# A change to a kernel

A Trainium2 kernel in raw Bass. Each change is traced through the code before it is run; then its result is given, and at the end why.

## The inputs

From the reference program:

~~~python
kernel_name = 'mk_seq_postln_d1_jaxref_r4_4f130a'
~~~

The reference program's inputs, by name, type and shape:

~~~text
L0_attn_x: float32 [4, 512, 1024]
L0_attn_wq: float32 [1024, 1024]
L0_attn_wk: float32 [1024, 256]
L0_attn_wv: float32 [1024, 256]
L0_attn_wo: float32 [1024, 1024]
L0_ffn_gate_t: int32 [3584, 1024]
L0_ffn_up_t: int32 [3584, 1024]
L0_ffn_down_t: int32 [1024, 3584]
L0_ffn_gate_s: float32 [3584]
L0_ffn_up_s: float32 [3584]
L0_ffn_down_s: float32 [1024]
~~~

## The kernel

This version passes the check below. Parts that the changes do not touch are left out, as marked.

~~~python
import collections
import itertools
from contextlib import ExitStack
import numpy as np
import concourse.bass as bass
from concourse import mybir
from concourse.alu_op_type import AluOpType as ALU
F32, F16, BF16, I32 = mybir.dt.float32, mybir.dt.float16, mybir.dt.bfloat16, mybir.dt.int32
ACT = mybir.ActivationFunctionType
P = 128
B, S, D = 4, 512, 1024
NH, NKV, HD = 32, 8, 32
REP = NH // NKV
FF = 3584
KD = D // P
NT = S // P
TILES = B * NT
HALF = 512
UH = 8
UNITS = NH // UH
NU = B * UNITS
UG = UH // REP
FC = FF // P
EPS = 1e-5
THETA = 10000.0
STK = 3 * HD
MROWS = 2
STKM = STK + MROWS
X_UP, W_UP = 2.0 ** 6, 2.0 ** 8
PROJ_DOWN = 1.0 / (X_UP * W_UP)
QK_UP = 2.0 ** 4
ATT_UP = 2.0 ** 6
OUT_DOWN = 1.0 / (ATT_UP * W_UP)
SCORE_DOWN = 1.0 / QK_UP ** 2
MAX_ONE = QK_UP ** 2
X1_UP = 2.0 ** 8
HID_BOUND = float(D) ** 2 / 2.0 ** 13
MASKED = -1.0e30
ROW_HEADS = (4, 2, 1, 1)
ROW_USES = [(i, h) for i in range(NT) for h in range(0, UH, ROW_HEADS[i])]
OUT_SLOTS = (4, 5, 7, 8, 9, 11, 12, 13, 14, 14, 15, 15)
NROW = len(ROW_USES)
KEY_HEADS = (1, 1, 2, 4)
KEY_USES = [(G, j, h) for G in range(UG) for j in reversed(range(NT)) for h in range(0, REP, KEY_HEADS[j])]
NKEY = len(KEY_USES)
SLOT = 46.0
HOP = .15
LANDS = 1.9
FIRST_MOVES, PAGE_MOVES, FORM_MOVES, TURN_MOVES, FORMS_MOVE = 1.3, 1.85, .95, 1.31, 3.3
HELD = 1e9
PROJ_US = {"q": 2.62, "kv": 5.2, "out": 5.2}
QS = 3
NNAT = 2
FIRST = (("x", 0, 0), ("wq", 0, 0), ("wq", 0, 1), ("x", 0, 1), ("wkv", 0, 0), ("wkv", 0, 1), ("wkv", 0, 2), ("wkv", 0, 3), ("x", 0, 2), ("x", 0, 3), ("wq", 1, 0), ("wq", 1, 1))
NFIRST = len(FIRST)
PE, SC, VE, PO, SY = "PE", "ACT", "DVE", "POOL", "SP"
PASSES = 2
PT = TILES // PASSES
PAIRS = PT // 2
NF = FC // 2
ROUNDS = PASSES * NF
USES = 2 * ROUNDS
ND = 6
PLAIN = 2 * (ND - 1)
DOWN_ROUNDS = [list(range(p * NF + 2 * d, p * NF + (2 * d + 2 if d < ND - 1 else NF))) for p in range(PASSES) for d in range(ND)]
DOWN_OF = {r: q for q, rounds in enumerate(DOWN_ROUNDS) for r in rounds}
A_FORMS = {"A11": 0, "A12": 1, "S3": 2, "A22": 3, "S1": 4, "S2": 5, "S4": 6}
B_FORMS = {"B11": 0, "B21": 1, "T1": 2, "T2": 3, "B22": 4, "T3": 5, "T4": 6}
PRODUCTS = [("P", False, "A11", "B11"), ("Y", False, "A12", "B21"), ("Z", False, "S1", "T1"), ("P", True, "S2", "T2"),
            ("Z", True, "S4", "B22"), ("P", True, "S3", "T3"), ("P", True, "A22", "T4")]
NPR = len(PRODUCTS)
def bank_set(use):
    return 2 if use in (1, 3) else use % 2
PRODUCT_ORDER = [(use, i) for use in range(USES) for i in range(NPR)]
for use in range(USES - 1):
    if use != 2 * NF - 1:
        at = PRODUCT_ORDER.index((use, NPR - 1))
        PRODUCT_ORDER[at:at + 2] = reversed(PRODUCT_ORDER[at:at + 2])
PRODUCT_N = {which: n + 1 for n, which in enumerate(PRODUCT_ORDER)}
BLOCKS = [(0, 0), (0, 1), (1, 1), (1, 0)]
DOWN_PRODUCTS = [(False, "A11", "B11", (0, 0)), (False, "S1", "T1", (1, 1)), (True, "S2", "T2", (0, 1)), (True, "S4", "B22", (0, 1)),
                 (True, "S3", "T3", (1, 1)), (False, "A12", "B21", (0, 0)), (True, "A22", "T4", (1, 0))]
DOWN_B = {"B11": 0, "T3": 1, "B21": 2, "B22": 3, "T1": 4, "T2": 5, "T4": 6}
DOWN_MADE = ["T1", "T3", "T2", "T4"]
HID_FORMS = ["A11", "S3", "A22", "S1", "S2", "A12", "S4"]
HID_MADE = ["S3", "S1", "S2", "S4"]
HID_PLAIN = ["A11", "A21", "A22", "A12"]
DOWNS = [(q, m) for q in range(PASSES * ND) for m in range(PAIRS * NPR if ND <= q < PASSES * ND - 1 else 2 * PT)]
LAST_DOWN = (PASSES * ND - 1, 2 * PT)
DOWNS.append(LAST_DOWN)
DOWN_N = {which: n for n, which in enumerate(DOWNS)}
def plain(n):
    return n < NF or n % NF >= PLAIN
def hid_forms(n):
    return HID_PLAIN if plain(n) else HID_FORMS
HID_BASE = [sum(len(hid_forms(r)) for r in range(n)) for n in range(ROUNDS + 1)]
def down_block(q, m):
    if plain(DOWN_ROUNDS[q][0]):
        return divmod(min(m, 2 * PT - 1), 2)
    pair, i = divmod(m, NPR)
    odd, half = DOWN_PRODUCTS[i][3]
    return 2 * pair + odd, half
def down_cols(q, m):
    h = down_block(q, m)[1]
    if q < LAST_DOWN[0] or m < 2 * PT - 1:
        return slice(h * HALF, (h + 1) * HALF)
    quarter = HALF // 2
    return slice(D - quarter, D) if m == 2 * PT else slice(D - 2 * quarter, D - quarter)
def down_before(q, m):
    earlier = [w for w in DOWNS[:DOWN_N[q, m]] if w[0] // ND == q // ND and down_block(*w) == down_block(q, m)]
    return earlier[-1] if earlier else None
DOWN_BEFORE = {which: down_before(*which) for which in DOWNS}
DOWN_LAST = {q: (q, m) for q, m in DOWNS}
def done_with(q, i):
    return [w for w in DOWNS if w[0] == q and down_block(*w)[0] == i][-1]
def room_after(n):
    p, r = divmod(n, NF)
    if p == 0:
        return DOWN_OF[r - 4] if r > 3 else None
    return DOWN_OF[p * NF + min(r - 3, PLAIN - 1)] if r > 2 else p * ND - 1
MADE = ["B11", "B21", "B22", "T1", "T3", "T2", "T4"]
FORM_LOADS = [(p, product[3], pair) for p in range(PASSES) for product in PRODUCTS for pair in range(PAIRS)]
FLIGHT = 3
FORM_RANK = 1.4
class Waits:
    def __init__(self, engine):
        self.engine, self.passed = engine, {}
    def wait_ge(self, sem, n):
        if n > self.passed.get(id(sem), 0):
            self.passed[id(sem)] = n
            self.engine.wait_ge(sem, n)
class Plan:
    def __init__(self):
        self.pieces, self.order, self.norms = {}, {e: [] for e in (PE, SC, VE, PO, SY)}, []
    def put(self, engine, rank, us, *name, after=(), takes=None, frees=None, lands=HOP, moves=0.0):
        assert name not in self.pieces, name
        self.pieces[name] = (engine, rank, us, after, takes, frees, lands, moves)
# ... lines 138 to 188 left out
    def nth(self, engine, *kinds):
        chosen = [(k, w) for k, w in self.order[engine] if k in kinds]
        return {(k, *w): i + 1 for i, (k, w) in enumerate(chosen)}
def attention_plan(plan):
    put = plan.put
    def units(u):
        return u // UNITS, u % UNITS
    ranks = {w: -200.0 + n for n, w in enumerate(FIRST)}
    for g in range(2, UNITS):
        for half in range(2):
            ranks["wq", g, half] = SLOT * (g - 3) + 5 * half
    for b in range(1, B):
        for t in range(NT):
# ... lines 202 to 208 left out
        before = n - 2 if n >= NFIRST + 2 else NFIRST - 1 if what == "wo" else -1
# ... lines 210 to 321 left out
def att_late(tile):
    return tile in (TILES - 3, TILES - 1)
def att_before(tile):
    earlier = [t for t in range(tile) if att_late(t) == att_late(tile)]
    return earlier[-1] if earlier else None
# ... lines 327 to 343 left out
        before = (pair, MADE[n - 1]) if n else (pair - 1, MADE[-1])
# ... lines 345 to 354 left out
def stats_free(plan, n):
    return [("norm", plan.norms[n - 2])] if n > 1 else []
def normed(plan, row, after, end):
    put = plan.put
    put(VE, end, .7, "norm_stats", row, after=after + ([("norm_stats", plan.norms[-1])] if plan.norms else []))
    if row < 2 * TILES - 1:
        put(PO, end + 1, 2.6, "newton", row, after=[("norm_stats", row)])
    put(SC, end + 4, 1.1, "norm", row, after=[("newton" if row < 2 * TILES - 1 else "norm_stats", row)])
    plan.norms.append(row)
def use_before(use):
    return use - 2 if use > 1 and use != 5 else None
def ffn_plan(plan):
# ... lines 367 to 386 left out
    def ended(use, i):
        return ("product", use // 2, use % 2, i)
# ... lines 389 to 455 left out
    for d, (q, m) in enumerate(DOWNS):
        at = down_at[q, m]
        p, part = divmod(q, ND)
# ... lines 459 to 470 left out
        if DOWN_BEFORE[q, m] is None:
            room += outputs if i == 0 else over
            room += [("out_store", tile - PT)] if p else []
        if part < ND - 1:
            put(VE, at + one / (1 if plain(rounds[0]) else 2), .72, "acc", q, m, after=[("down", q, m)] + room)
        else:
            put(VE, at + one, 2.2, "acc", q, m, after=[("down", q, m), ("ds_scale", p), ("add_x1", tile)] + room + stats_free(plan, len(plan.norms)))
        if part == ND - 2 and (q, m) == done_with(q, i):
            put(PO, at + one + 1, 2.4, "scale_row", tile, after=[("acc", q, m), ("ds_scale", p)])
            put(SY, at + one, .4, "last_x1", tile, moves=PAGE_MOVES, after=over + ([("down", *DOWN_LAST[q - 1])] if p else []) + (
                [("add_x1", tile - 1)] if tile else []))
            put(VE, at + one + 5, 1.25, "add_x1", tile, after=[("scale_row", tile), ("last_x1", tile)])
        if h and part == ND - 1 and (q, m) == done_with(q, i):
            normed(plan, TILES + tile, [("acc", q, m)], at + one + 1)
            put(SY, at + one + 8, .4, "out_store", tile, moves=PAGE_MOVES, after=[("norm", TILES + tile)])
# ... lines 486 to 526 left out
def block_kernel(nc, xT, x, wq, wkv, wo, gateT, upT, downT, gate_s, up_s, down_s,
                 rope, causal, identH, identB, out):
    bound_dram = nc.dram_tensor("scale_bounds_spill", [P, 2], F32, kind="Internal").ap()
    x1_dram = nc.dram_tensor("x1_spill", [TILES, P, D], F32, kind="Internal").ap()
    att_dram = nc.dram_tensor("att_spill", [B, NT, P, 2, KD, P], F16, kind="Internal").ap()
    wF_dram = nc.dram_tensor("weight_forms_spill", [2 * NF, P, NPR * HALF], F16, kind="Internal").ap()
    wd_dram = nc.dram_tensor("w_down_spill", [NF, P, 2 * D], F16, kind="Internal").ap()
    xF_dram = nc.dram_tensor("x1_forms_spill", [TILES // 2, NPR, P, 2 * HALF], F16, kind="Internal").ap()
# ... lines 535 to 543 left out
    with ctx:
        def sem(name):
            return ctx.enter_context(nc.semaphore(name))
        def sb(where, name, shape, dt):
            return where.enter_context(nc.sbuf_tensor(name, [P, *shape], dt))
        bank = [ctx.enter_context(nc.psum_tensor(f"bank{i}", [P, HALF], F32)) for i in range(8)]
        TRANS, PV_BANK = 2, [7] * (NU * UG - 1) + [3]
# ... lines 551 to 562 left out
        A = ctx.enter_context(ExitStack())
# ... lines 564 to 587 left out
        first_page = [p_all[:, i * D:(i + 1) * D] for i in range(5)] + [
            wo_p[:, :, :, :].rearrange("p a k c -> p (a k c)").bitcast(F32)[:, i * D:(i + 1) * D] for i in range(NFIRST - 5)]
        p_starts = [REP * sum(S - m * P for m in range(j)) for j in range(NT + 1)]
        p32 = [p_all[:, p_starts[j]:p_starts[j + 1]].rearrange("p (h c) -> p h c", h=REP) for j in range(NT)]
        A.close()
        BB = ctx.enter_context(ExitStack())
        xF = sb(BB, "x1_forms", [PAIRS, NPR, KD * P], F16)
        gate_t = sb(BB, "gate_blocks", [4, HALF], F32)
        w_form = sb(BB, "weight_forms", [4, NPR, HALF], F16)
        w_page = [sb(BB, f"w_page{i}", [D], F32) for i in range(2)]
        att = [att, sb(BB, "att_parts_late", [2, KD, P], F16)]
        up_t = sb(BB, "up_blocks", [3, HALF], F32)
        ring = [sb(BB, f"down_forms{i}", [3 * NPR * HALF], F16) for i in range(3)]
        hid_f = [r[:, 0:2 * NPR * HALF].rearrange("p (f a c) -> p f a c", f=NPR, a=2) for r in ring]
        wd_f = [r[:, 2 * NPR * HALF:3 * NPR * HALF].rearrange("p (f c) -> p f c", f=NPR) for r in ring]
        hid_end, wd_end = 8 * HALF, 12 * HALF
        hid_p = [ring[i][:, at:at + hid_end].rearrange("p (f a c) -> p f a c", f=4, a=2)
                 for i, at in ((0, 0), (1, 0), (2, 0), (0, wd_end))]
        wd_p = [ring[i][:, at:at + 2 * D].rearrange("p (c d) -> p c d", c=2)
                for i, at in ((0, hid_end), (1, hid_end), (2, hid_end), (2, wd_end + 2 * D))]
        ds, x1_row = (ring[1][:, wd_end + 2 * D * i:wd_end + 2 * D * (i + 1)].bitcast(F32) for i in range(2))
        last = ring[2][:, wd_end:wd_end + 2 * D].bitcast(F32)
        acc = sb(BB, "acc", [PT, D], F32)
        s_const, s_tab, s_scale, s_set = sem("const_dma"), sem("rope_dma"), sem("scale_dma"), sem("const_set")
        s_first = [sem(f"first_page_dma{i}") for i in range(NFIRST)]
        s_page = [sem(f"page_dma{i}") for i in range(2)]
        s_hi, s_lo = sem("split_hi"), sem("split_lo")
        s_proj, s_proj_taken, s_v = sem("projected"), sem("projection_taken"), sem("v_copied")
        s_rot, s_add, s_nhi, s_nlo = sem("rotated"), sem("rope_added"), sem("nat_hi"), sem("nat_lo")
        s_stack = [sem(f"stack_dma{i}") for i in range(NNAT)]
        s_sq, s_max, s_part, s_mtr, s_mcopy = (
            sem("score_q"), sem("row_max"), sem("max_part"), sem("max_tr"), sem("max_copied"))
        s_mrow = [sem(f"max_row_dma{n}") for n in range(MROWS)]
        s_sk, s_exp, s_caus, s_pv = sem("score_k"), sem("exp"), sem("causal"), sem("pv")
        s_pre, s_sums = sem("presum"), sem("sums")
        s_scale_att, s_ahi, s_alo = sem("att_scaled"), sem("att_hi"), sem("att_lo")
        s_att = [sem(f"att_store_dma{i}") for i in range(2)]
        s_att_in = [sem(f"att_load_dma{i}") for i in range(2)]
        s_row = [sem(f"row_load_dma{i}") for i in range(2)]
        s_res, s_stat, s_newton, s_norm = sem("residual"), sem("norm_stat"), sem("newton"), sem("normed")
        s_right = sem("last_right_normed")
        s_x1 = [sem(f"x1_store_dma{i}") for i in range(2)]
        s_x1hi, s_x1lo = sem("x1_hi"), sem("x1_lo")
        s_x1f, s_xF = sem("x1_form"), sem("x1_form_store_dma")
        s_xF_in = [[sem(f"x1_form{i}_load_dma{pair}") for pair in range(PAIRS)] for i in range(NPR)]
        s_wpage = [sem(f"w_page_dma{i}") for i in range(2)]
        s_cast, s_wform = sem("w_cast"), sem("w_form")
        s_prod, s_copy, s_blk, s_silu, s_hid = sem("product"), sem("copied"), sem("block_sum"), sem("silu"), sem("hidden")
        s_hform, s_dform = sem("hid_form"), sem("down_form")
        s_wst, s_win = ([sem(f"weight_forms_{what}_dma{i}") for i in range(4)] for what in ("store", "load"))
        s_dst, s_din = [sem(f"w_down_store_dma{i}") for i in range(4)], [sem(f"w_down_load_dma{i}") for i in range(4)]
        s_hhi, s_hlo, s_down, s_acc = sem("hid_hi"), sem("hid_lo"), sem("down"), sem("acc")
        s_bound_out, s_bound_in = sem("bound_store_dma"), sem("bound_load_dma")
        s_bound, s_ds, s_ds_in, s_xrow, s_scaled, s_added = (
            sem("bound"), sem("ds_scaled"), sem("ds_dma"), sem("x1_row_dma"), sem("row_scaled"), sem("x1_added"))
# ... lines 643 to 650 left out
        splits = [w for k, w in plan.order[SY] if k == "page_load"]
        split_n = {w: n for n, w in enumerate(splits)}
        for engine, kind in ((SC, "split_hi"), (VE, "split_lo")):
            assert [w for k, w in plan.order[engine] if k == kind] == splits, kind
# ... lines 655 to 668 left out
        def row_of(tile):
            return page[tile % 2] if tile >= TILES - 2 else row[tile % 2]
        def x1_form_of(pair, form):
            even, odd = row_of(2 * pair), row_of(2 * pair + 1)
            left, right = slice(0, HALF), slice(HALF, D)
            return {"B11": even[:, left], "B21": even[:, right], "B22": odd[:, right], "T1": t1[:, :],
                    "T3": odd[:, left], "T2": t1[:, :], "T4": odd[:, left]}[form]
        def before_form(on, pair, form):
            on.wait_ge(s_norm, norm_n["norm", 2 * pair + (form not in ("B11", "B21"))])
            if form[0] == "T":
                on.wait_ge(s_x1f, form_n["x1_form", pair, form])
        def page_of(n):
            if n < NFIRST:
                return first_page[n], s_first[n], 1
            return page[n % 2][:, :], s_page[n % 2], (n - NFIRST) // 2 + 1
        def parts_of(what, b, j):
            if what == "x":
                return [xT_p[:, a, :, j * P:(j + 1) * P] for a in range(2)]
            if what == "wkv":
                return [wkv_p[:, a, 2 * j:2 * j + 2, :] for a in range(2)]
            if what == "wq":
                return [wq_p[:, a, 4 * j:4 * j + 4, b * UH * HD:(b + 1) * UH * HD] for a in range(2)]
            return [wo_p[:, a, j:j + 1, :] for a in range(2)]
        def source_of(what, b, j):
            if what == "wkv":
                return wkv[j]
            if what == "wo":
                return wo[:, j:j + 1, :]
            return (xT if what == "x" else wq)[b, j]
        def as_parts(what, page):
            return page.rearrange("p (k c) -> p k c", k={"x": KD, "wkv": 2, "wq": 4, "wo": 1}[what])
        hform_n = plan.nth(PO, "hid_form")
        dform_n = plan.nth(VE, "d_form")
        def lo_n(n, form):
            return HID_BASE[n] + hid_forms(n).index(form) + 1
        def place_of(n):
            return n % 4 if n < NF else (1, 2, 0, 3)[n % NF - PLAIN]
        def din_n(n):
            return (n - NF) // 4 + 1
        def hid_of(n, form):
            if plain(n):
                k = HID_PLAIN.index(form)
                return hid_p[place_of(n)][:, k], gate_t[:, k, :]
            made = {"S3": up_t[:, 0, :], "S1": up_t[:, 1, :], "S2": up_t[:, 2, :], "S4": up_t[:, 0, :]}
            return hid_f[n % NF % 3][:, HID_FORMS.index(form)], made[form] if form in made else gate_t[:, HID_PLAIN.index(form), :]
        def place_free(on, n):
            old = room_after(n)
            if old is not None:
                on.wait_ge(s_down, DOWN_N[DOWN_LAST[old]] + 1)
            on.wait_ge(s_last, 2 * PT * (n // NF))
        def key_n(u, G, j, h):
            return u * NKEY + KEY_USES.index((G, j, h))
        def kv_of(u, h):
            return (u % UNITS) * UG + h // REP
        PROJ_LAST_Q = max(n for w, n in proj_n.items() if w[0] != "out") + 1
        def stacked(on, r):
            for i in range(NNAT):
                on.wait_ge(s_stack[i], 16 * ((r - i) // NNAT + 1))
        def scores_over(on):
            on.wait_ge(s_proj, PROJ_LAST_Q)
            on.wait_ge(s_sk, NU * NKEY)
            stacked(on, len(rot_n) - 1)
            for n in range(MROWS):
                on.wait_ge(s_mrow[n], 16 * NU)
# ... lines 733 to 747 left out
        def projections_over(on):
            attention_over(on)
            on.wait_ge(s_proj, len(proj))
        def outputs_over(on):
            projections_over(on)
            on.wait_ge(s_lo, len(splits))
            on.wait_ge(s_xF, 16 * len(made_n))
            for i in range(2):
                on.wait_ge(s_x1[i], 8 * TILES)
                on.wait_ge(s_att[i], 16 * NU * UG)
        def tensor_program(e):
            on = Waits(e)
            def trans_free(key):
                n = trans_n[key]
                if n:
                    kind, which = trans[n - 1]
                    if kind == "max_tr":
                        on.wait_ge(s_mcopy, which[0] + 1)
                    else:
                        on.wait_ge(s_scale_att, 4 * (which[0] * UG + which[1]) + 1)
            tb = bank[TRANS][:, :].bitcast(F16)
            for kind, which in plan.order[PE]:
                if kind == "proj":
                    what, w, part, k = which
                    n = proj_n[which[:3]]
                    if k == 0 and n > 1:
                        before = proj[n - 2]
                        name = ("residual", before[1], before[2]) if before[0] == "out" else (
                            "rotate", "q" if before[0] == "q" else "k", before[1], before[2])
                        on.wait_ge(s_proj_taken, taken[name])
                    rows = slice(part * P, (part + 1) * P)
                    if what == "out":
                        if k == 0:
                            late = att_late(w)
                            on.wait_ge(s_att_in[late], 16 * len([t for t in range(w + 1) if att_late(t) == late]))
                        on.wait_ge(s_lo, split_n["wo", 0, k] + 1)
                        dst, cols = bank[n % 2][:, :], slice(part * HALF, (part + 1) * HALF)
                        left, right = att[att_late(w)], wo_p
                        rows = slice(0, P)
                    elif what == "q":
                        b, g = divmod(w, UNITS)
                        on.wait_ge(s_lo, split_n["x", b, part] + 1)
                        on.wait_ge(s_lo, split_n["wq", g, k // 4] + 1)
                        dst, cols = bank[n % 2][:, 0:UH * HD], slice(g * UH * HD, (g + 1) * UH * HD)
                        left, right = xT_p, wq_p
                    else:
                        on.wait_ge(s_lo, split_n["x", w, part] + 1)
                        on.wait_ge(s_lo, split_n["wkv", 0, k // 2] + 1)
                        dst, cols = bank[n % 2][:, :], slice(0, 2 * NKV * HD)
                        left, right = xT_p, wkv_p
                    for m, (a, c) in enumerate(((0, 0), (0, 1), (1, 0))):
                        last = k == KD - 1 and m == 2
                        t = nc.tensor.matmul(dst, left[:, a, k, rows], right[:, c, k, cols],
                                             start=k == 0 and m == 0, stop=last)
                    if last:
                        t.then_inc(s_proj, 1)
                elif kind == "score_q":
                    u, i, h0 = which
                    b, m, n = u // UNITS, row_n[which], (i + 1) * P
                    to = bank[3 + m % 2][:, 0:ROW_HEADS[i] * n].rearrange("p (h c) -> p h c", c=n)
                    on.wait_ge(s_const, 48)
                    stacked(on, max(rot_n["q", u, i], rot_n["k", b, i]))
                    on.wait_ge(s_max, m - 1)
                    for h in range(ROW_HEADS[i]):
                        nc.tensor.matmul(to[:, h, :], qT[0:STK, u % QS, h0 + h, i * P:n],
                                         kT[0:STK, b % 2, kv_of(u, h0 + h), 0:n], start=h == 0, stop=False,
                                         skip_group_check=True)
                    nc.tensor.matmul(to[:, :, i * P:n], idB[:, :], cmask[:, :].unsqueeze(1).broadcast_to([P, ROW_HEADS[i], P]),
                                     start=False, stop=True, skip_group_check=True).then_inc(s_sq, 1)
                elif kind == "max_tr":
# ... lines 818 to 825 left out
                elif kind == "score_k":
                    u, G, j, h0 = which
                    b, lo, m, n = u // UNITS, j * P, key_n(*which), S - j * P
                    to = bank[5 + m % 2][:, 0:KEY_HEADS[j] * n].rearrange("p (h c) -> p h c", c=n)
                    on.wait_ge(s_set, 2)
# ... lines 831 to 834 left out
                    heads = slice(G * REP + h0, G * REP + h0 + KEY_HEADS[j])
                    nc.tensor.matmul(to, kT[0:STKM, b % 2, (u % UNITS) * UG + G, lo:lo + P],
                                     qT[0:STKM, u % QS, heads, lo:S], start=True, stop=True).then_inc(s_sk, 1)
                elif kind == "pv":
                    u, G, j = which
                    b, lo, q = u // UNITS, j * P, u * UG + G
                    value = v32[:, b % 2, j, ((u % UNITS) * UG + G) * HD:((u % UNITS) * UG + G + 1) * HD]
                    on.wait_ge(s_caus, key_n(u, G, j, REP - KEY_HEADS[j]) + 1)
# ... lines 843 to 847 left out
                    for h in range(REP):
                        t = nc.tensor.matmul(bank[PV_BANK[q]][h * HD:(h + 1) * HD, lo:S], value, p32[j][:, h, :],
                                             start=j == NT - 1, stop=j == 0, tile_position=(0, h * HD),
                                             skip_group_check=True)
# ... lines 852 to 932 left out
                                on.wait_ge(s_dform, dform_n["d_form", r, b_form])
                            else:
                                on.wait_ge(s_din[(r - NF) % 4], 16 * din_n(r))
                            for a in range(2):
                                t = nc.tensor.matmul(to[:, :], hid_f[r % NF % 3][:, HID_FORMS.index(a_form), a, pair * P:(pair + 1) * P],
                                                     wd_f[r % NF % 3][:, DOWN_B[b_form], :], start=not added and r == rounds[0] and a == 0,
                                                     stop=r == rounds[-1] and a == 1, skip_group_check=True)
                    t.then_inc(s_down, 1)
        def scalar_program(e):
            on = Waits(e)
            e.dma_start(tab[:, :, :, :], rope).then_inc(s_tab, 16)
            for kind, which in plan.order[SC]:
                if kind == "split_hi":
                    n = split_n[which]
                    if n == NFIRST - 2:
                        e.dma_start(idH[:, :], identH).then_inc(s_const, 16)
                        e.dma_start(idB[:, :], identB).then_inc(s_const, 16)
                        e.dma_start(cmask[:, :], causal).then_inc(s_const, 16)
                    elif n == NFIRST + 2:
                        e.dma_start(sg[:, :], gate_s).then_inc(s_scale, 16)
                        e.dma_start(su[:, :], up_s).then_inc(s_scale, 16)
                    src, arrived, times = page_of(n)
                    on.wait_ge(arrived, 16 * times)
                    if which[0] == "wo":
                        on.wait_ge(s_lo, NFIRST)
                    if which[0] == "x" and which[1]:
                        on.wait_ge(s_proj, proj_n["q", which[1] * UNITS - 1, which[2]] + 1)
                    nc.scalar.activation(parts_of(*which)[0], as_parts(which[0], src), ACT.Copy,
                                         scale=X_UP if which[0] == "x" else W_UP).then_inc(s_hi, 1)
                elif kind == "v_copy":
                    b, t = which
                    n, nk = proj_n["kv", b, t], NKV * HD
                    on.wait_ge(s_proj, n + 1)
                    on.wait_ge(s_pv, (b - 1) * UNITS * UG * NT)
                    nc.scalar.activation(v32[:, b % 2, t, :], bank[n % 2][:, nk:2 * nk], ACT.Copy,
                                         scale=PROJ_DOWN).then_inc(s_v, 1)
                elif kind == "nat_hi":
                    r = rot_n[which]
                    on.wait_ge(s_add, r + 1)
                    on.wait_ge(s_set, 2)
                    on.wait_ge(s_stack[r % NNAT], 16 * (r // NNAT))
                    rows = nat[:, r % NNAT, :, 0:STK].rearrange("p h (f c) -> p h f c", f=3)
                    fields = slice(0, 3, 2) if which[0] == "k" else slice(0, 2)
                    ta = ropeA[:, r % NNAT, :].rearrange("p (h c) -> p h c", h=UH)
                    nc.scalar.activation(rows[:, :, fields, :], ta.unsqueeze(2).broadcast_to([P, UH, 2, HD]),
                                         ACT.Copy).then_inc(s_nhi, 1)
                elif kind == "exp":
                    u, G, j, h0 = which
                    m, q, heads, n = key_n(*which), u * UG + G, KEY_HEADS[j], S - j * P
                    on.wait_ge(s_sk, m + 1)
                    if q == 0:
                        on.wait_ge(s_lo, NFIRST)
                    on.wait_ge(s_pv, q * NT - j)
                    if j < 2:
                        on.wait_ge(s_sums, q)
                    else:
                        on.wait_ge(s_pre, 2 * q - (j - 2))
                    nc.scalar.activation(p32[j][:, h0:h0 + heads, :], bank[5 + m % 2][:, 0:heads * n].rearrange(
                        "p (h c) -> p h c", c=n), ACT.Exp, scale=SCORE_DOWN).then_inc(s_exp, 1)
                elif kind == "att_hi":
                    u, G = which
                    q = u * UG + G
                    on.wait_ge(s_scale_att, 4 * (q + 1))
                    on.wait_ge(s_att[q % 2], 32 * (q // 2))
                    nc.scalar.activation(att_s[q % 2][:, 0, :], over_sum[:, :], ACT.Copy,
                                         scale=ATT_UP).then_inc(s_ahi, 1)
                elif kind == "x1_hi":
                    before_form(on, *which)
                    on.wait_ge(s_xF, 16 * made_n[which])
                    nc.scalar.activation(x1_p[:, 0, :], x1_form_of(*which), ACT.Copy, scale=X1_UP).then_inc(s_x1hi, 1)
                elif kind == "norm":
                    n = ln_n[which[0]]
# ... lines 1005 to 1007 left out
                    if which[0] == 2 * TILES - 1:
                        to = to[:, 0:HALF]
                    nc.scalar.activation(to, to, ACT.Identity, bias=rstd[:, slot, 2:3], scale=rstd[:, slot, 1:2]).then_inc(s_norm, 1)
                elif kind == "w_cast":
                    n, (w, r, c) = w_n[which], which
# ... lines 1013 to 1020 left out
                    else:
# ... lines 1022 to 1024 left out
                        to = wd_p[place_of(r)][:, c, :]
                    nc.scalar.activation(to, w_page[n % 2][:, :].bitcast(I32), ACT.Copy).then_inc(s_cast, 1)
                elif kind == "copy":
                    n, w, i = which
# ... lines 1029 to 1037 left out
                    elif n:
# ... lines 1039 to 1041 left out
                        else:
                            on.wait_ge(s_hlo, HID_BASE[n])
                    nc.scalar.activation(to, strassen[bank_set(use)][("Y", "Z", "P")[i]][:, :], ACT.Copy).then_inc(s_copy, 1)
                elif kind == "silu":
                    n, k = which
# ... lines 1047 to 1050 left out
                    else:
                        on.wait_ge(s_prod, PRODUCT_N[2 * n, NPR - 1])
                        on.wait_ge(s_hlo, HID_BASE[n])
                    src = gate_t[:, k, :] if k < 3 else strassen[bank_set(2 * n)]["P"][:, :]
                    nc.scalar.activation(gate_t[:, k, :], src, ACT.Silu,
                                         scale=sg[:, 2 * (n % NF) + r:2 * (n % NF) + r + 1]).then_inc(s_silu, 1)
                elif kind == "hid_hi":
                    n, form = which
                    to, made = hid_of(n, form)
                    if form in HID_MADE:
                        on.wait_ge(s_hform, hform_n["hid_form", n, form])
                    else:
                        on.wait_ge(s_hid, 4 * n + HID_PLAIN.index(form) + 1)
                    if n > 1:
                        projections_over(on)
                    place_free(on, n)
                    nc.scalar.activation(to[:, 0, :], made, ACT.Copy).then_inc(s_hhi, 1)
        def vector_program(e):
            on = Waits(e)
            def half_stats(row, h, src):
                n = ln_n[row]
                on.wait_ge(s_norm, n - 1)
                nc.vector.bn_stats(stats[:, n % 2, h, :], src).then_inc(s_half, 1)
            for kind, which in plan.order[VE]:
                if kind == "split_lo":
                    n = split_n[which]
                    src, arrived, times = page_of(n)
                    hi, lo = parts_of(*which)
                    on.wait_ge(arrived, 16 * times)
                    on.wait_ge(s_hi, n + 1)
                    nc.vector.scalar_tensor_tensor(lo, as_parts(which[0], src), X_UP if which[0] == "x" else W_UP, hi,
                                                   ALU.mult, ALU.subtract).then_inc(s_lo, 1)
                elif kind == "rotate":
                    what, w, t = which
                    r, kin = rot_n[which], int(what == "k")
                    n = proj_n["kv" if kin else "q", w, t]
                    on.wait_ge(s_proj, n + 1)
                    if kin:
                        on.wait_ge(s_v, v_n[w, t])
                    on.wait_ge(s_tab, 16)
                    on.wait_ge(s_nhi, r + 1 - NNAT)
                    on.wait_ge(s_nlo, r + 1 - NNAT)
                    on.wait_ge(s_add, r - 1)
                    src = bank[n % 2][:, 0:UH * HD].rearrange("p (h c) -> p h c", h=UH)
                    ta = ropeA[:, r % NNAT, :].rearrange("p (h c) -> p h c", h=UH)
                    tb = ropeB[:, r % 2, :].rearrange("p (h c) -> p h c", h=UH)
                    q = HD // 2
                    def tabled(m, lo, hi):
                        return tab[:, t:t + 1, 2 * kin + m, lo:hi].broadcast_to([P, UH, hi - lo])
                    nc.vector.tensor_tensor(ta, src, tabled(0, 0, HD), ALU.mult)
                    nc.vector.tensor_tensor(tb[:, :, 0:q], src[:, :, q:HD], tabled(1, 0, q), ALU.mult)
                    nc.vector.tensor_tensor(tb[:, :, q:HD], src[:, :, 0:q], tabled(1, q, HD), ALU.mult).then_inc(s_proj_taken, 1)
                elif kind == "nat_lo":
                    r = rot_n[which]
                    on.wait_ge(s_add, r + 1)
                    on.wait_ge(s_nhi, r + 1)
                    rows = nat[:, r % NNAT, :, 0:STK].rearrange("p h (f c) -> p h f c", f=3)
                    ta = ropeA[:, r % NNAT, :].rearrange("p (h c) -> p h c", h=UH)
                    nc.vector.tensor_tensor(rows[:, :, 1 if which[0] == "k" else 2, :], ta, rows[:, :, 0, :],
                                            ALU.subtract).then_inc(s_nlo, 1)
                elif kind == "row_max":
                    u, i, h0 = which
# ... lines 1113 to 1118 left out
                elif kind == "max_parts":
                    u = which[0]
                    on.wait_ge(s_max, NROW * (u + 1))
                    on.wait_ge(s_mtr, u)
                    nc.vector.tensor_scalar(m_p[:, :, 0, :], mx[:, u % 2], -SCORE_DOWN, None, ALU.mult).then_inc(s_part, 1)
                    on.wait_ge(s_part, 2 * u + 1)
                    nc.vector.scalar_tensor_tensor(m_p[:, :, 1, :], mx[:, u % 2], -SCORE_DOWN, m_p[:, :, 0, :],
                                                   ALU.mult, ALU.subtract).then_inc(s_part, 1)
                elif kind == "max_copy":
                    u = which[0]
# ... lines 1129 to 1139 left out
                elif kind == "att_scale":
# ... lines 1141 to 1147 left out
                    on.wait_ge(s_pv, NT * (q + 1))
                    nc.vector.tensor_tensor(over_sum[:, :], bank[PV_BANK[q]][:, :], over_sum[:, :], ALU.mult).then_inc(s_scale_att, 1)
                elif kind == "att_lo":
                    u, G = which
# ... lines 1152 to 1154 left out
                    nc.vector.scalar_tensor_tensor(att_s[q % 2][:, 1, :], over_sum[:, :], ATT_UP, att_s[q % 2][:, 0, :],
                                                   ALU.mult, ALU.subtract).then_inc(s_alo, 1)
                elif kind == "residual":
                    tile, h = which
# ... lines 1159 to 1163 left out
                    nc.vector.scalar_tensor_tensor(r[:, cols], bank[n % 2][:, :], OUT_DOWN, r[:, cols],
                                                   ALU.mult, ALU.add).then_inc(s_proj_taken, 1)
                    on.wait_ge(s_proj_taken, taken["residual", tile, h])
                    half_stats(tile, h, r[:, cols])
                elif kind == "norm_stats":
# ... lines 1169 to 1174 left out
                    on.wait_ge(s_stat, 3 * n + 1)
                    nc.vector.tensor_scalar(v, mv[:, slot, 1:2], EPS, 0.5, ALU.add, ALU.mult).then_inc(s_stat, 1)
                    on.wait_ge(s_stat, 3 * n + 2)
                    nc.vector.tensor_scalar(r.bitcast(I32), v.bitcast(I32), -0.5, float(0x5F3759DF - 2 ** 22 - 2 ** 31),
                                            ALU.mult, ALU.add).then_inc(s_stat, 1)
                    if which[0] != 2 * TILES - 1:
                        continue
# ... lines 1182 to 1184 left out
                    for m in range(3):
                        nc.vector.tensor_scalar(w, r, r, v, ALU.mult, ALU.mult).then_inc(s_newton, 1)
                        on.wait_ge(s_newton, 7 * n + 2 * m + 1)
                        nc.vector.tensor_scalar(r, w, 1.5, r, ALU.subtract, ALU.mult).then_inc(s_newton, 1)
                        on.wait_ge(s_newton, 7 * n + 2 * m + 2)
                    nc.vector.tensor_scalar(w, mv[:, slot, 0:1], r, -1.0, ALU.mult, ALU.mult).then_inc(s_newton, 1)
                    on.wait_ge(s_newton, 7 * n + 7)
                    right = acc[:, PT - 1, HALF:D]
                    nc.vector.tensor_scalar(right, right, r, w, ALU.mult, ALU.add).then_inc(s_right, 1)
                elif kind == "x1_lo":
                    before_form(on, *which)
                    on.wait_ge(s_x1hi, made_n[which] + 1)
                    nc.vector.scalar_tensor_tensor(x1_p[:, 1, :], x1_form_of(*which), X1_UP, x1_p[:, 0, :],
                                                   ALU.mult, ALU.subtract).then_inc(s_x1lo, 1)
                elif kind == "bound":
                    if which[0] == 0:
# ... lines 1201 to 1208 left out
                    on.wait_ge(s_bound, 2)
                    nc.vector.tensor_scalar(sc[:, 4:5], sc[:, 2:3], sc[:, 3:4], HID_BOUND, ALU.mult, ALU.mult).then_inc(s_bound, 1)
                    on.wait_ge(s_bound, 3)
                    nc.vector.tensor_scalar(sc[:, 5:6], sc[:, 4:5], 1e-30, None, ALU.max).then_inc(s_bound, 1)
                    on.wait_ge(s_bound, 4)
                    nc.vector.reciprocal(sc[:, 6:7], sc[:, 5:6]).then_inc(s_bound, 1)
                    on.wait_ge(s_bound, 5)
                    nc.vector.tensor_scalar(sg[:, :], sg[:, :], 1.0 / X1_UP, None, ALU.mult)
                    nc.vector.tensor_scalar(su[:, :], su[:, :], sc[:, 6:7], 1.0 / X1_UP, ALU.mult, ALU.mult).then_inc(s_bound, 1)
                elif kind == "w_form":
                    use, k = which
# ... lines 1220 to 1222 left out
                    on.wait_ge(s_wform, 4 * use + k)
                    to, left, right, op = ((4, 2, 3, ALU.add), (5, 4, 0, ALU.subtract), (6, 1, 5, ALU.subtract),
                                           (2, 0, 2, ALU.subtract))[k]
                    nc.vector.tensor_tensor(form[to], form[left], form[right], op).then_inc(s_wform, 1)
                elif kind == "d_form":
# ... lines 1228 to 1230 left out
                    on.wait_ge(s_dform, dform_n["d_form", n, form] - 1)
                    to, left, right, op = {"T1": (4, 1, 0, ALU.subtract), "T3": (1, 3, 1, ALU.subtract),
                                           "T2": (5, 1, 0, ALU.add), "T4": (6, 2, 5, ALU.subtract)}[form]
                    nc.vector.tensor_tensor(b[:, to, :], b[:, left, :], b[:, right, :], op).then_inc(s_dform, 1)
# ... lines 1235 to 1241 left out
                elif kind == "hidden":
# ... lines 1243 to 1250 left out
                    nc.vector.scalar_tensor_tensor(gate_t[:, k, :], src, su[:, ch:ch + 1], gate_t[:, k, :],
                                                   ALU.mult, ALU.mult).then_inc(s_hid, 1)
                elif kind == "hid_lo":
                    n, form = which
                    to, made = hid_of(n, form)
                    on.wait_ge(s_hhi, lo_n(n, form))
                    nc.vector.tensor_tensor(to[:, 1, :], made, to[:, 0, :], ALU.subtract).then_inc(s_hlo, 1)
                elif kind == "ds_scale":
                    on.wait_ge(s_ds_in, 16 * (which[0] + 1))
                    nc.vector.tensor_scalar(ds, ds, sc[:, 5:6], None, ALU.mult).then_inc(s_ds, 1)
                elif kind == "acc":
                    q, m = which
# ... lines 1263 to 1276 left out
                    else:
                        on.wait_ge(s_ds, p + 1)
                        added = 2 * (p * PT + i) + h + (which == LAST_DOWN)
                        on.wait_ge(s_last, added - 1)
                        nc.vector.tensor_tensor(last[:, cols], got[:, :], ds[:, cols], ALU.mult).then_inc(s_acc, 1)
                        on.wait_ge(s_acc, n + 1)
                        on.wait_ge(s_added, p * PT + i + 1)
# ... lines 1284 to 1295 left out
        def gpsimd_program(e):
# ... lines 1297 to 1300 left out
            for kind, which in plan.order[PO]:
# ... lines 1302 to 1321 left out
                elif kind == "newton":
# ... lines 1323 to 1325 left out
                    for m in range(3):
                        nc.gpsimd.tensor_scalar(w, r, r, v, ALU.mult, ALU.mult).then_inc(s_newton, 1)
                        on.wait_ge(s_newton, 7 * n + 2 * m + 1)
                        nc.gpsimd.tensor_scalar(r, w, 1.5, r, ALU.subtract, ALU.mult).then_inc(s_newton, 1)
                        on.wait_ge(s_newton, 7 * n + 2 * m + 2)
                    nc.gpsimd.tensor_scalar(w, mv[:, n % 2, 0:1], r, -1.0, ALU.mult, ALU.mult).then_inc(s_newton, 1)
                elif kind == "scale_row":
                    tile = which[0]
                    p, i = divmod(tile, PT)
                    on.wait_ge(s_ds, p + 1)
                    on.wait_ge(s_acc, DOWN_N[done_with(p * ND + ND - 2, i)] + 1)
                    nc.gpsimd.tensor_tensor(acc[:, i, :], acc[:, i, :], ds, ALU.mult).then_inc(s_scaled, 1)
                elif kind == "hid_form":
                    n, form = which
# ... lines 1340 to 1342 left out
                    if form == "S3":
                        nc.gpsimd.tensor_tensor(to, gate_t[:, 0, :], gate_t[:, 1, :], ALU.subtract).then_inc(s_hform, 1)
                    elif form == "S1":
                        nc.gpsimd.tensor_tensor(to, gate_t[:, 1, :], gate_t[:, 2, :], ALU.add).then_inc(s_hform, 1)
                    elif form == "S2":
                        on.wait_ge(s_hform, k - 1)
                        nc.gpsimd.tensor_tensor(to, up_t[:, 1, :], gate_t[:, 0, :], ALU.subtract).then_inc(s_hform, 1)
                    else:
                        on.wait_ge(s_hform, k - 1)
                        on.wait_ge(s_hlo, lo_n(n, "S3"))
                        nc.gpsimd.tensor_tensor(to, gate_t[:, 3, :], up_t[:, 2, :], ALU.subtract).then_inc(s_hform, 1)
                elif kind == "x1_form":
                    pair, form = which
# ... lines 1356 to 1360 left out
                    if form == "T1":
                        on.wait_ge(s_x1lo, made_n[pair, "B22"])
                        nc.gpsimd.tensor_tensor(to, odd[:, left], even[:, left], ALU.subtract).then_inc(s_x1f, 1)
                    elif form == "T3":
                        on.wait_ge(s_x1[1], 16 * (pair + 1))
                        nc.gpsimd.tensor_tensor(to, odd[:, right], odd[:, left], ALU.subtract).then_inc(s_x1f, 1)
                    elif form == "T2":
                        on.wait_ge(s_x1lo, made_n[pair, "T1"] + 1)
                        nc.gpsimd.tensor_tensor(to, odd[:, left], even[:, left], ALU.add).then_inc(s_x1f, 1)
                    else:
                        on.wait_ge(s_x1lo, made_n[pair, "T3"] + 1)
                        nc.gpsimd.tensor_tensor(to, even[:, right], t1[:, :], ALU.subtract).then_inc(s_x1f, 1)
        def sync_program(e):
            on = Waits(e)
            for kind, which in plan.order[SY]:
                if kind == "page_load":
                    n = split_n[which]
                    dst, arrived, times = page_of(n)
                    if n >= NFIRST + 2:
                        on.wait_ge(s_hi, n - 1)
                        on.wait_ge(s_lo, n - 1)
                    e.dma_start(as_parts(which[0], dst), source_of(*which)).then_inc(arrived, 16)
                elif kind == "stack":
                    what, w, t = which
# ... lines 1385 to 1423 left out
                elif kind == "row_load":
# ... lines 1425 to 1427 left out
                    if tile >= TILES - 2:
                        on.wait_ge(s_lo, len(splits))
                        on.wait_ge(s_row[tile % 2], 16 * (tile // 2))
                    else:
# ... lines 1432 to 1516 left out
def rope_tables():
    freqs = (np.float32(1.0) / np.float32(THETA) ** (np.arange(0, HD, 2, dtype=np.float32) / np.float32(HD))).astype(np.float32)
    ang = np.outer(np.arange(S, dtype=np.float32), freqs).astype(np.float32).astype(np.float64)
    cos, sin = np.cos(ang), np.sin(ang)
    c, s = np.concatenate([cos, cos], 1), np.concatenate([-sin, sin], 1)
    k = PROJ_DOWN * QK_UP
    q = k / np.sqrt(HD)
    t = np.stack([c * q, s * q, c * k, s * k], 1).astype(np.float32)
    return np.ascontiguousarray(t.reshape(NT, P, 4, HD).transpose(1, 0, 2, 3))
def causal_mask():
    i = np.arange(P)
    return np.where(i[None, :] > i[:, None], MASKED, 0.0).astype(np.float32)
def kernel(**inputs):
# ... lines 1530 to 1534 left out
    def heads_split(w, n):
        return w.reshape(D, n, HD)[:, :, even_odd].reshape(D, n * HD)
    def chunked(w):
        return w.reshape(KD, P, -1).transpose(1, 0, 2)
# ... lines 1539 to 1559 left out
    args = {k: nc.dram_tensor(k, v.shape, mybir.dt.from_np(v.dtype), kind="ExternalInput").ap() for k, v in arrays.items()}
    out = nc.dram_tensor("out", [TILES, P, D], F32, kind="ExternalOutput").ap()
# ... lines 1562 to 1565 left out
~~~

## The check

Each version is built for the chip and then run in the instruction-level simulator with its race detector on. The run must end, and the outputs must be finite and agree with the reference within bounds. A version can fail by a data race, a semaphore race, a deadlock, NaN or inf, wrong values, a read of memory that it has not written, or a refusal by the build. The simulator fills memory that was never written with NaN and refuses most reads of bytes that still belong to an earlier tile.

## Change 1, to the kernel above

~~~diff
--- before.py
+++ after.py
@@ -53,6 +53,7 @@
 NNAT = 2
 FIRST = (("x", 0, 0), ("wq", 0, 0), ("wq", 0, 1), ("x", 0, 1), ("wkv", 0, 0), ("wkv", 0, 1), ("wkv", 0, 2), ("wkv", 0, 3), ("x", 0, 2), ("x", 0, 3), ("wq", 1, 0), ("wq", 1, 1))
 NFIRST = len(FIRST)
+HALVED = 3
 PE, SC, VE, PO, SY = "PE", "ACT", "DVE", "POOL", "SP"
 PASSES = 2
 PT = TILES // PASSES
@@ -612,6 +613,7 @@
         s_first = [sem(f"first_page_dma{i}") for i in range(NFIRST)]
         s_page = [sem(f"page_dma{i}") for i in range(2)]
         s_hi, s_lo = sem("split_hi"), sem("split_lo")
+        s_half_hi, s_half_lo = sem("first_half_hi"), sem("first_half_lo")
         s_proj, s_proj_taken, s_v = sem("projected"), sem("projection_taken"), sem("v_copied")
         s_rot, s_add, s_nhi, s_nlo = sem("rotated"), sem("rope_added"), sem("nat_hi"), sem("nat_lo")
         s_stack = [sem(f"stack_dma{i}") for i in range(NNAT)]
@@ -786,8 +788,15 @@
                         rows = slice(0, P)
                     elif what == "q":
                         b, g = divmod(w, UNITS)
-                        on.wait_ge(s_lo, split_n["x", b, part] + 1)
-                        on.wait_ge(s_lo, split_n["wq", g, k // 4] + 1)
+                        n_x, n_w = split_n["x", b, part], split_n["wq", g, k // 4]
+                        if n_x < HALVED and k < KD // 2:
+                            on.wait_ge(s_half_lo, n_x + 1)
+                        else:
+                            on.wait_ge(s_lo, n_x + 1)
+                        if n_w < HALVED and k % 4 < 2:
+                            on.wait_ge(s_half_lo, n_w + 1)
+                        else:
+                            on.wait_ge(s_lo, n_w + 1)
                         dst, cols = bank[n % 2][:, 0:UH * HD], slice(g * UH * HD, (g + 1) * UH * HD)
                         left, right = xT_p, wq_p
                     else:
@@ -957,8 +966,13 @@
                         on.wait_ge(s_lo, NFIRST)
                     if which[0] == "x" and which[1]:
                         on.wait_ge(s_proj, proj_n["q", which[1] * UNITS - 1, which[2]] + 1)
-                    nc.scalar.activation(parts_of(*which)[0], as_parts(which[0], src), ACT.Copy,
-                                         scale=X_UP if which[0] == "x" else W_UP).then_inc(s_hi, 1)
+                    up = X_UP if which[0] == "x" else W_UP
+                    hi, whole = parts_of(*which)[0], as_parts(which[0], src)
+                    if n < HALVED:
+                        mid = hi.shape[1] // 2
+                        nc.scalar.activation(hi[:, 0:mid], whole[:, 0:mid], ACT.Copy, scale=up).then_inc(s_half_hi, 1)
+                        hi, whole = hi[:, mid:], whole[:, mid:]
+                    nc.scalar.activation(hi, whole, ACT.Copy, scale=up).then_inc(s_hi, 1)
                 elif kind == "v_copy":
                     b, t = which
                     n, nk = proj_n["kv", b, t], NKV * HD
@@ -1077,9 +1091,15 @@
                     src, arrived, times = page_of(n)
                     hi, lo = parts_of(*which)
                     on.wait_ge(arrived, 16 * times)
+                    up, whole = X_UP if which[0] == "x" else W_UP, as_parts(which[0], src)
+                    if n < HALVED:
+                        mid = hi.shape[1] // 2
+                        on.wait_ge(s_half_hi, n + 1)
+                        nc.vector.scalar_tensor_tensor(lo[:, 0:mid], whole[:, 0:mid], up, hi[:, 0:mid],
+                                                       ALU.mult, ALU.subtract).then_inc(s_half_lo, 1)
+                        hi, lo, whole = hi[:, mid:], lo[:, mid:], whole[:, mid:]
                     on.wait_ge(s_hi, n + 1)
-                    nc.vector.scalar_tensor_tensor(lo, as_parts(which[0], src), X_UP if which[0] == "x" else W_UP, hi,
-                                                   ALU.mult, ALU.subtract).then_inc(s_lo, 1)
+                    nc.vector.scalar_tensor_tensor(lo, whole, up, hi, ALU.mult, ALU.subtract).then_inc(s_lo, 1)
                 elif kind == "rotate":
                     what, w, t = which
                     r, kin = rot_n[which], int(what == "k")
~~~

### Trace

**1. The diff in order.**
- `HALVED = 3`: a new module constant.
- `s_half_hi, s_half_lo`: two new semaphores.
- `tensor_program`, branch `what == "q"`: the two `s_lo` waits become conditional, with `s_half_lo` used for low k of splits 0..2. This touches reads of `xT_p` and `wq_p`.
- `scalar_program`, `split_hi`: for n < 3 the Copy is cut along the chunk dimension. The first part increments `s_half_hi`, the second `s_hi`.
- `vector_program`, `split_lo`: the same cut. The first part waits on `s_half_hi` and increments `s_half_lo`. The second waits on `s_hi` and increments `s_lo`.

**2. Names and semaphore budget.** Could two more semaphores exceed the core's supply? From the printed declarations: 4+12+2+2+3+4+2+5+2+4+2+3+2+2+2+4+1+2+2+2 = 62, then `s_xF_in` 7×4 = 28 makes 90, and the rest through `s_added` adds 39, giving 129. Eight omitted lines hold a few more, such as `s_half` and `s_last`. The core has 256, of which some are reserved, and two more should fit. `s_half_hi` does not rebind the existing `s_half`, and the strings `first_half_hi` and `first_half_lo` are new among the printed ones. In the PE program `n_x` and `n_w` leave `n`, the projection number, untouched, so `bank[n % 2]` is unchanged.

**3. Which splits are halved.** `split_n` follows the SP order. The ranks `-200.0 + n` over `FIRST` point to x00 = 0, wq00 = 1, wq01 = 2, x01 = 3. The rest of the planner is partly left out. The test on PE and the tests on ACT and DVE all use the same `split_n`, so they agree about which splits are halved. If a wkv split fell below 3, its consumer would wait only on `s_lo`, which still comes after both halves.

**4. Shapes.** For x, `xT_p[:, a, :, j * P:(j + 1) * P]` is [128, 8, 128], so mid = 4. `as_parts` makes the page [128, 8, 128] as well. `hi[:, 0:4]` and `whole[:, 0:4]` are both [128, 4, 128], and the rest [128, 4, 128]. For wq, `parts_of` gives [128, 4, 256] and the page is 4 by 256, so mid = 2. Both parts are [128, 2, 256]. Together the parts cover each page exactly once. The operands remain SBUF tensors starting at partition 0 with an immediate scalar, legal on ACT and DVE. The f16 and f32 offsets are multiples of their element sizes.

**5. ACT and DVE by hand.**
- n = 0: ACT waits on `s_first[0]` ≥ 16, copies chunks 0..3, `s_half_hi` = 1; copies 4..7, `s_hi` = 1. DVE waits on the page, then `s_half_hi` ≥ 1, writes lo 0..3, `s_half_lo` = 1; waits `s_hi` ≥ 1, writes lo 4..7, `s_lo` = 1.
- n = 1: the values become 2 everywhere. n = 2: they become 3.
- n = 3: there is no half; ACT raises `s_hi` to 4, and DVE waits `s_hi` ≥ 4 and raises `s_lo` to 4.

Does every split still raise `s_hi` and `s_lo` exactly once? Yes, because only the final instruction of each carries those increments. Waits such as `s_hi, n - 1`, `s_lo, NFIRST` and `s_lo, len(splits)` therefore keep their meaning. `s_half_hi` is raised by ACT alone and `s_half_lo` by DVE alone, so no wait can be met by a foreign increment.

**6. PE waits for the first projection, w = 0, part = 0.**
- k = 0: x: 0 < 3 and 0 < 4, `s_half_lo` ≥ 1. wq00: 1 < 3 and k % 4 = 0, `s_half_lo` ≥ 2. The matmuls read x chunk 0 and wq chunk 0, each hi and lo. The lo writes are those counted; DVE had waited for `s_half_hi` 1 and 2, so the hi writes come before them.
- k = 1: the same, chunks 1, inside mid = 2 and mid = 4.
- k = 2: x chunk 2 is in the first half. wq has k % 4 = 2, so `s_lo` ≥ 2 and the second wq half is in place. k = 3 is alike.
- k = 4: x takes `s_lo` ≥ 1, already passed. wq01: n_w = 2, k % 4 = 0, `s_half_lo` ≥ 3, covering chunks 4 and 5.
- k = 6, 7: `s_lo` ≥ 3, the second half of wq01.

The boundaries agree with `KD // 2` = 4 and 2. `Waits` drops only waits no larger than one already passed on the same semaphore, each counter being monotone.

**7. Later consumers.** Part 1 has n_x = 3, so `s_lo` ≥ 4. With g = 1 and part 0, n_x = 0 uses `s_half_lo` ≥ 1 for k < 4 and `s_lo` ≥ 1 beyond, while wq10 needs its full `s_lo`. For b = 1, g = 0, n_x is large and takes `s_lo`. The wq00 half count is long satisfied, and those weights are not rewritten by another split. The kv branch still waits on the full `s_lo`.

**8. Overlap of PE reads with the second-half writes.** The x wait alone would let PE read x chunks 0..3 while ACT or DVE writes 4..7. At part 0 the reads end in row chunk 3, offset 3·512+127, and the writes start at 4·512. For wq, chunks 0,1 and 2,3 are separate rows likewise. These bytes do not meet.

**9. Page reuse.** The first pages lie in `p_all` and `wo_p`. Does any overwrite start before the first-half reads finish? `exp` with q = 0 waits `s_lo` ≥ 12, and the wo `split_hi` has the same wait. DVE is strict FIFO, as the Trainium skill's TensorE page states, and each split's DVE chain waited on both ACT increments. Each first-half instruction also carries its own increment, and its reads precede those of the second half in the same queue. The overwrite is ordered behind both.

**10. Cycles.** ACT waits on nothing new. DVE waits additionally on `s_half_hi`, which ACT raises before the `s_hi` it already needed. PE waits on a DVE increment earlier than the old one. No cycle can form from these edges.

**11. Weighing.** No fault was found. Values are element by element the same. The riskiest new access is PE's k = 0 read of the freshly written halves, closed by `on.wait_ge(s_half_lo, n_w + 1)` with DVE's `on.wait_ge(s_half_hi, n + 1)`. What remains uncertain is only the omitted planner and close lines. The forecast is that the version should pass.

Verdict before the run: it passes the check (chance of passing: 95 in 100).

### Result

The version passed the check.

## Why change 1 passed

A near version deadlocked:

~~~text
DeadlockException: Deadlock detected!
simulate(): machine quiescent with 49 timeline(s) still parked — deadlock:
  core 0 I-11775: parked on SemWait { wait: SyncWait { sync_type: semaphore, id: 126, ant_name: Some("rope_added"), wait_mode: sem_ge_imm, wait_value: Some(9), wait_reg: None }, receive_overhead_ns: 4 }
  core 0 I-14582: parked on SemWait { wait: SyncWait { sync_type: semaphore, id: 131, ant_name: Some("score_q"), wait_mode: sem_ge_imm, wait_value: Some(6), wait_reg: None }, receive_overhead_ns: 7 }
[cut]
~~~

From that version to this one:

~~~diff
--- before.py
+++ after.py
@@ -794,5 +794,5 @@
                         else:
                             on.wait_ge(s_lo, n_x + 1)
-                        if n_x < HALVED and k % 4 < 2:
+                        if n_w < HALVED and k % 4 < 2:
                             on.wait_ge(s_half_lo, n_w + 1)
                         else:
~~~

The easiest break is at the q projections that pair a halved x split with an unhalved wq split. `s_half_lo` is raised once for each split with `n < HALVED`, so it ends at 3. In `FIRST` order, `("wq", 1, 0)` is split 10. For the projection g = 1, part 0 of batch 0, `n_x` is 0 and `n_w` is 10.

The passing line `if n_w < HALVED and k % 4 < 2:` sends that pair to `on.wait_ge(s_lo, n_w + 1)`, a value of 11 that `s_lo` reaches.

The near version tested `n_x` there but waited with `n_w + 1`. At k = 0 it asked `s_half_lo` for 11, which never comes. TensorE stops in its queue, and the work behind it parks.

The printed part of the message shows only downstream waits. `rope_added` ≥ 9 likely is `on.wait_ge(s_add, r + 1)` at r = 8: the first rotation after the four q and four k of unit 0 and batch 0. The `score_q` wait is likely another consumer. The line naming the half semaphore is not in the printed part.

The rule comes from the code: where only the first few items raise a semaphore, the guard of a wait on it must test the index its value is built from, and the value must not exceed the increments issued. In the passing version both agree, and the mid points 4 and 2 match `k < KD // 2` and `k % 4 < 2`.

On a chip. No chip run of this version is shown, and a pass in the simulator leaves that open.

The trace in hindsight. The forecast was right. Steps 6 and 7 decided it, above all step 7's case g = 1, part 0, where "wq10 needs its full `s_lo`"; that is exactly the pair on which the near version hung. Recounted: `s_half_lo` ends at 3, the printed semaphores, without the two new ones, total 62 + 28 + 39 = 129, and `("wq", 1, 0)` is split 10 in `FIRST` order. 

Step 3 took the split order from the ranks, with the planner partly left out. Step 2 could not count the omitted declarations. The pass settles both for the simulator. Step 11 named the k = 0 read as riskiest, whereas the near version broke at the mixed halved and unhalved pair that step 7 covers.

To carry over. When a change gives only the first few items an extra semaphore, check for each operand that the guard tests the same index as the wait value, and try the pair where one operand is among those items and the other is not.
